# A change to a kernel

A Trainium2 kernel in raw Bass. Each change is traced through the code before it is run; then its result is given, and at the end why.

## The inputs

From the reference program:

~~~python
kernel_name = 'mk_conv_preact_d2_conv_nhwc768_r2_3e757d'
~~~

The reference program's inputs, by name, type and shape:

~~~text
x: float32 [4, 32, 32, 384]
L0_conv_in_proj_w: float32 [384, 384]
L0_conv_conv_w: float32 [192, 1, 3, 3]
L0_conv_conv_b: float32 [192]
L0_conv_x_proj_w: float32 [4, 56, 192]
L0_conv_dt_projs_w: float32 [4, 192, 24]
L0_conv_dt_projs_b: float32 [4, 192]
L0_conv_A_logs: float32 [768, 16]
L0_conv_Ds: float32 [768]
L0_conv_out_norm_g: float32 [192]
L0_conv_out_norm_b: float32 [192]
L0_conv_out_proj_w: float32 [384, 192]
L1_conv_router_w: float32 [4, 384]
L1_conv_router_b: float32 [4]
L1_conv_fc1_w: float32 [4, 96, 384]
L1_conv_fc1_b: float32 [4, 96]
L1_conv_fc2_w: float32 [4, 384, 96]
L1_conv_fc2_b: float32 [4, 384]
~~~

## The kernel

This version passes the check below. Parts that the changes do not touch are left out, as marked.

~~~python
from contextlib import ExitStack
import concourse.bass as bass
from concourse import mybir
F32 = mybir.dt.float32
BF16 = mybir.dt.bfloat16
ALU = mybir.AluOpType
ACT = mybir.ActivationFunctionType
AX_X = mybir.AxisListType.X
P = 128
BATCH = 4
HW = 32
L = HW * HW
C = 384
NC = C // P
DI = 192
HALF = DI - P
N = 16
R = 24
DIRS = 4
KIND = 3
PAIRS = BATCH // 2
TT = L // P
PAD = HW + 2
EXPERTS = 4
HID = 96
BANK = 512
PIECES = 3
PR = 32
UNIT = N
GROUP = 2 * UNIT
GROUPS = PAIRS * 2 * KIND
RING = 4
CROW_RING = 8
HC_RING = 8
LAG = 5
AHEAD = 2
C_AHEAD = 3
PREP = 3
LN2 = 0.693147
LOG_MAX = 80.0
def need(eng, semaphore, value):
    if isinstance(value, int) and value <= 0:
        return
    eng.wait_ge(semaphore, value)
def halves():
    return [slice(q * BANK, (q + 1) * BANK) for q in range(L // BANK)]
def head(nc, d, keep, keep_from):
    with ExitStack() as ctx:
        def sb(name, shape, dt=F32):
            return ctx.enter_context(nc.sbuf_tensor("h_" + name, shape, dt))
        def sem(name):
            return ctx.enter_context(nc.semaphore("h_" + name))
        eye, gavg = keep["eye"], keep["gavg"]
        win = sb("win", [P, NC, C])
        wx = sb("wx", [P, DIRS * KIND, P])
        conv_p = sb("conv_p", [P, KIND, 10])
        xin = sb("xin", [P, 2, TT, C])
        xt = sb("xt", [P, 2, NC, L])
        xn = sb("xn", [P, 2, NC, L])
        xpad = sb("xpad", [P, KIND, PAD, PAD])
        acc = sb("acc", [P, KIND, L])
        xc = sb("xc", [P, KIND, L])
        xct = sb("xct", [P, KIND, L])
        zt = sb("zt", [P, TT, 2 * DI])
        hi = sb("hi", [2 * PR, 2, L], BF16)
        mid = sb("mid", [2 * PR, 2, L], BF16)
        lo = sb("lo", [2 * PR, 2, L], BF16)
        rest = sb("rest", [2 * PR, L])
        dts = sb("dts", [P, 2, L])
        st = sb("st", [P, NC, 2, 6])
        mv = sb("mv", [P, BATCH, NC, 2])
        gmean = sb("gmean", [P, BATCH, NC])
        dev = sb("dev", [P, BATCH, NC])
        chan_var = sb("chan_var", [P, BATCH, NC])
        rstd = sb("rstd", [P, BATCH, NC])
        std = sb("std", [P, BATCH, NC])
        eps = sb("eps", [P, 1])
        big = [ctx.enter_context(nc.psum_tensor(f"h_big{i}", [P, L], F32)) for i in range(2)]
        pz = [ctx.enter_context(nc.psum_tensor(f"h_pz{i}", [P, BANK], F32)) for i in range(2)]
        pst = ctx.enter_context(nc.psum_tensor("h_pst", [P, BANK], F32))
        weights_in = sem("weights_in")
        kept_in = sem("kept_in")
        x_in = [sem(f"x_in{b}") for b in range(BATCH)]
        xt_out = [sem(f"xt_out{b}") for b in range(BATCH)]
# ... lines 85 to 92 stand in the diff
        xpad_ready = sem("xpad_ready")
# ... lines 94 to 100 stand in the diff
        xd_done = sem("xd_done")
        hi_ready = sem("hi_ready")
        rest_ready = sem("rest_ready")
        mid_ready = sem("mid_ready")
        lo_ready = sem("lo_ready")
        bc_out = [sem(f"bc_out{i}") for i in range(2)]
# ... lines 107 to 112 stand in the diff
                sp.dma_start(t[:], src).then_inc(weights_in, 16)
            for b in range(BATCH):
                if b >= 2:
                    sp.wait_ge(turned, NC * (b - 1))
                sp.dma_start(xin[:, b % 2], d["x"][b].rearrange("(t p) c -> p t c", p=P)).then_inc(x_in[b], 16)
            for pair in range(PAIRS):
                for b in (2 * pair, 2 * pair + 1):
                    sp.wait_ge(xt_ready, NC * (b + 1))
                    sp.dma_start(d["xt"][b].rearrange("c p l -> p c l"), xt[:, b % 2]).then_inc(xt_out[b], 16)
                sp.wait_ge(z_ready, TT * (pair + 1))
                sp.dma_start(d["sz"][pair], zt[:]).then_inc(z_out, 16)
                sp.wait_ge(xc_ready, KIND * (pair + 1))
                sp.dma_start(d["u"][pair, 0].rearrange("t p l -> p t l"), xc[:]).then_inc(u_out, 16)
                sp.wait_ge(xct_ready, KIND * (pair + 1))
                sp.dma_start(d["u"][pair, 1].rearrange("t p l -> p t l"), xct[:]).then_inc(u_out, 16)
                for k in range(DIRS):
                    i = xd(pair, k)
                    sp.wait_ge(lo_ready, i + 1)
                    for piece, t in enumerate((hi, mid, lo)):
                        for m in range(2):
                            sp.dma_start(d["bc"][pair, k, m, piece * PR:(piece + 1) * PR], t[m * PR:(m + 1) * PR, i % 2])\
                              .then_inc(bc_out[i % 2], 16)
                    sp.dma_start(d["dts"][pair, k], dts[2 * PR:P, i % 2]).then_inc(bc_out[i % 2], 16)
            for name, src in keep_from.items():
                sp.dma_start(keep[name][:], src).then_inc(kept_in, 16)
            sp.wait_ge(kept_in, 16 * len(keep_from))
            for b in range(BATCH):
                sp.wait_ge(xt_out[b], 16)
            sp.wait_ge(z_out, 16 * PAIRS)
            sp.wait_ge(u_out, 32 * PAIRS)
            for i in range(2):
                sp.wait_ge(bc_out[i], 16 * 7 * PAIRS * DIRS // 2)
# ... lines 145 to 184 stand in the diff
                                mm = pe.matmul(buf[:, q], win[:, c, 0:P], xn[:, kind, c, q], start=(c == 0), stop=(c == NC - 1))
                        else:
                            for b in range(2):
                                for c in range(NC):
# ... lines 189 to 195 stand in the diff
                        for c in range(NC):
                            mm = pe.matmul(pz[i % 2][:, b * DI:(b + 1) * DI], xn[:, b, c, t * P:(t + 1) * P], win[:, c, DI:C],
                                           start=(c == 0), stop=(c == NC - 1))
# ... lines 199 to 283 stand in the diff
            links = [0]
            def link(ins):
                links[0] += 1
# ... lines 287 to 343 stand in the diff
            for pair in range(PAIRS):
                for kind in range(KIND):
                    pool.wait_ge(xc_ready, pair * KIND + kind + 1)
                    need(pool, u_out, 32 * pair)
                    need(pool, xd_done, DIRS * pair)
                    nc.gpsimd.tensor_copy(xct[:, kind].rearrange("p (w h) -> p h w", w=HW),
                                          xc[:, kind].rearrange("p (h w) -> p h w", h=HW)).then_inc(xct_ready, 1)
def scan(nc, d, keep):
    with ExitStack() as ctx:
        def sb(name, shape, dt=F32):
            return ctx.enter_context(nc.sbuf_tensor("s_" + name, shape, dt))
        def sem(name):
            return ctx.enter_context(nc.semaphore("s_" + name))
        eye = keep["eye"]
        bc = sb("bc", [PIECES * PR, 2, 2, L], BF16)
        pick = sb("pick", [PIECES * PR, 2, N * P], BF16)
        dtr = sb("dtr", [2 * PR, 2, L])
        wdt = sb("wdt", [2 * PR, 2, P])
        par = sb("par", [P, 2, N + 3])
        u = sb("u", [P, 2, L])
        amin = sb("amin", [P, 2, N])
        aexp = sb("aexp", [P, 2, N])
        aneg = sb("aneg", [P, 2, N])
        dt_ = sb("dt", [P, 2, L])
        dtu = sb("dtu", [P, 2, L])
        ez = sb("ez", [P, L])
        rz = sb("rz", [P, L])
        lz = sb("lz", [P, L])
        qz = sb("qz", [P, L])
        a = sb("a", [P, RING, L])
        h = sb("h", [P, RING, L])
        hc = sb("hc", [P, HC_RING, L])
        du = sb("du", [P, L])
        crow = sb("crow", [P, CROW_RING, L])
        dsum = sb("dsum", [P, 1])
        yout = sb("yout", [P, L])
        pb = ctx.enter_context(nc.psum_tensor("s_pb", [P, 2, L], F32))
        pc = ctx.enter_context(nc.psum_tensor("s_pc", [P, L], F32))
        py = ctx.enter_context(nc.psum_tensor("s_py", [P, L], F32))
        dt_loads = [sem(f"dt_loads{i}") for i in range(2)]
        loads = [sem(f"loads{i}") for i in range(2)]
        b_row = sem("b_row")
        c_row = sem("c_row")
        crow_ready = sem("crow_ready")
        a_ready = sem("a_ready")
        b_ready = sem("b_ready")
        h_ready = sem("h_ready")
        hc_ready = sem("hc_ready")
        y_added = sem("y_added")
        y_taken = sem("y_taken")
        y_stored = sem("y_stored")
        z_done = sem("z_done")
        z_taken = sem("z_taken")
        e_ready = sem("e_ready")
        l_ready = sem("l_ready")
        q_ready = sem("q_ready")
        s_ready = sem("s_ready")
        s2_ready = sem("s2_ready")
        s3_ready = sem("s3_ready")
        dt_ready = sem("dt_ready")
        dtu_ready = sem("dtu_ready")
        amin_ready = sem("amin_ready")
        aexp_ready = sem("aexp_ready")
        a_neg_ready = sem("a_neg_ready")
        dsum_ready = sem("dsum_ready")
        skip_ready = sem("skip_ready")
        block = ctx.enter_context(nc.Block())
        def groups(eng, body):
            body(0, False)
            with eng.Fori(1, GROUPS - 1) as g:
                body(g, False)
            body(GROUPS - 1, True)
        def prepares(n, s, last):
            return n == PREP and not (last and s == 1)
        def c_steps(j, last):
            s, n = j // UNIT, j % UNIT
            steps = [j + C_AHEAD]
            if not (last and s == 1):
                if n == PREP:
# ... lines 423 to 427 left out
            return [i for i in steps if not (last and i >= GROUP)]
# ... lines 429 to 431 left out
        def _(sp):
            def load(s, rows):
                bc_row, kind, dts_row, par_row, u_row = rows
                for dst, src, arrived in (
# ... lines 436 to 442 left out
                ):
                    sp.dma_start(dst, src.rearrange("a p l -> p (a l)")).then_inc(arrived[s], 16)
            def rows_of(g, s):
                po, kind = g // KIND, g % KIND
                pair, k = po // 2, po % 2 + 2 * s
                return (pair * DIRS + k) * 2, kind, pair * DIRS + k, k * KIND + kind, g
# ... lines 449 to 467 left out
        def _(pe):
            def dt_product(g, s):
                pe.wait_ge(dt_loads[s], (g + 1) * DT_LOADED)
                for q in halves():
                    mm = pe.matmul(pc[:, q], wdt[:, s], dtr[:, s, q], start=True, stop=True)
                mm.then_inc(z_done, 1)
            def add_y(g, j):
# ... lines 475 to 477 left out
                if n == 0:
                    need(pe, y_taken, g)
                for q in halves():
                    mm = pe.matmul(py[:, q], eye[:], hc[:, n % HC_RING, q], start=(n == 0), stop=(n == GROUP - 1))
                mm.then_inc(y_added, 1)
            def spread_c(g, j, last=False):
# ... lines 484 to 487 left out
                need(pe, crow_ready, step)
                if n == PREP + C_AHEAD and not (last and s == 1):
                    pe.wait_ge(z_taken, g * 2 + j // UNIT + 2)
                for q in halves():
                    mm = pe.matmul(pc[:, q], pick[:, s, n * P:(n + 1) * P], bc[:, s, 1, q], start=True, stop=True)
                mm.then_inc(c_row, 1)
            def body(g, last):
                first = isinstance(g, int) and g == 0
                for j in range(GROUP):
                    s, n = j // UNIT, j % UNIT
                    step = g * GROUP + j
                    need(pe, h_ready, step - 1)
                    for q in halves():
                        mm = pe.matmul(pb[:, j % 2, q], pick[:, s, n * P:(n + 1) * P], bc[:, s, 0, q], start=True, stop=True)
                    mm.then_inc(b_row, 1)
                    rows = c_steps(j, last)
                    for c in rows[:-1]:
                        spread_c(g, c, last)
# ... lines 506 to 510 left out
                    if prepares(n, s, last):
# ... lines 512 to 515 left out
                    for c in rows[-1:]:
                        spread_c(g, c, last)
# ... lines 518 to 525 left out
        def _(act):
            def take_z(g, s, unit):
                act.wait_ge(z_done, unit + 1)
                act.wait_ge(dt_loads[s], (g + 1) * DT_LOADED)
                need(act, dt_ready, unit)
                nc.scalar.activation(rz[:], pc[:], ACT.Identity, bias=par[:, s, N:N + 1]).then_inc(z_taken, 1)
# ... lines 532 to 539 left out
            def ln_z(unit):
                act.wait_ge(e_ready, 2 * unit + 2)
                nc.scalar.activation(lz[:], ez[:], ACT.Ln, bias=1.0).then_inc(l_ready, 1)
            def decay(g, j):
# ... lines 544 to 548 left out
                need(act, h_ready, step - RING + 1)
                nc.scalar.activation(a[:, j % RING], dt_[:, s], ACT.Exp, scale=aneg[:, s, n:n + 1]).then_inc(a_ready, 1)
            def take_c(g, j):
                step = g * GROUP + j
                need(act, hc_ready, step - CROW_RING + 1)
                act.wait_ge(c_row, step + 1)
                nc.scalar.copy(crow[:, j % CROW_RING], pc[:]).then_inc(crow_ready, 1)
            def body(g, last):
                for j in range(GROUP):
                    s, n = j // UNIT, j % UNIT
                    rows = c_steps(j, last)
                    for c in rows[:-1]:
                        take_c(g, c)
                    if not (last and j + AHEAD >= GROUP):
# ... lines 563 to 565 left out
                    if last and s == 1:
# ... lines 567 to 586 left out
        def _(dve):
# ... lines 588 to 590 left out
            def softplus_1(unit):
                dve.wait_ge(e_ready, 2 * unit + 2)
                nc.vector.tensor_scalar(qz[:], ez[:], 1.0, -1.0, ALU.add, ALU.add).then_inc(q_ready, 1)
            def softplus_2(unit, s):
                dve.wait_ge(q_ready, unit + 1)
                dve.wait_ge(l_ready, unit + 1)
                nc.vector.tensor_tensor(qz[:], lz[:], qz[:], ALU.subtract).then_inc(s_ready, 1)
                dve.wait_ge(aexp_ready, unit + 1)
                nc.vector.tensor_scalar(aneg[:, s], aexp[:, s], -1.0, None, ALU.mult).then_inc(a_neg_ready, 1)
            def softplus_3(unit):
                dve.wait_ge(s2_ready, unit + 1)
                nc.vector.scalar_tensor_tensor(lz[:], ez[:], LN2, qz[:], ALU.mult, ALU.max).then_inc(s3_ready, 1)
            def softplus_4(unit, s):
                dve.wait_ge(s3_ready, unit + 1)
                nc.vector.scalar_tensor_tensor(dt_[:, s], rz[:], 0.0, lz[:], ALU.max, ALU.add).then_inc(dt_ready, 1)
            def take_y(g):
                dve.wait_ge(y_added, g * GROUP + GROUP)
                dve.wait_ge(skip_ready, g + 1)
                need(dve, y_stored, g * 16)
                nc.vector.tensor_tensor(yout[:], du[:], py[:], ALU.add).then_inc(y_taken, 1)
            def skip_part(g):
                dve.wait_ge(loads[1], (g + 1) * LOADED)
                nc.vector.tensor_tensor(dsum[:], par[:, 1, N + 1:N + 2], par[:, 1, N + 2:N + 3], ALU.add).then_inc(dsum_ready, 1)
                dve.wait_ge(dsum_ready, g + 1)
                need(dve, y_taken, g)
                nc.vector.tensor_scalar(du[:], u[:, 1], dsum[:], None, ALU.mult).then_inc(skip_ready, 1)
            def body(g, last):
                for j in range(GROUP):
# ... lines 619 to 627 left out
                    nc.vector.tensor_tensor(pb[:, j % 2], dtu[:, s], pb[:, j % 2], ALU.mult).then_inc(b_ready, 1)
                    dve.wait_ge(b_ready, step + 1)
                    dve.wait_ge(a_ready, step + 1)
                    need(dve, hc_ready, step - RING + 1)
                    f = flow(s)
                    nc.vector.tensor_tensor_scan(h[:, j % RING, f], a[:, j % RING, f], pb[:, j % 2, f], 0.0, ALU.mult, ALU.add)\
                      .then_inc(h_ready, 1)
                    if last and s == 1:
# ... lines 636 to 655 left out
        def _(pool):
            def add_e(unit):
                pool.wait_ge(s_ready, unit + 1)
                nc.gpsimd.tensor_tensor(qz[:], qz[:], ez[:], ALU.add).then_inc(s2_ready, 1)
            def times_u(g, unit, s):
                pool.wait_ge(loads[s], (g + 1) * LOADED)
                pool.wait_ge(dt_ready, unit + 1)
                nc.gpsimd.tensor_tensor(dtu[:, s], dt_[:, s], u[:, s], ALU.mult).then_inc(dtu_ready, 1)
            def body(g, last):
                for j in range(GROUP):
# ... lines 666 to 669 left out
                    need(pool, y_added, step - HC_RING + 1)
                    nc.gpsimd.tensor_tensor(hc[:, j % HC_RING], h[:, j % RING], crow[:, j % CROW_RING], ALU.mult).then_inc(hc_ready, 1)
                    if last and s == 1:
# ... lines 673 to 680 left out
def tail(nc, d, keep):
    with ExitStack() as ctx:
        def sb(name, shape, dt=F32):
            return ctx.enter_context(nc.sbuf_tensor("t_" + name, shape, dt))
        def sem(name):
            return ctx.enter_context(nc.semaphore("t_" + name))
        eye, gavg, wout, gam, bet, wr, rb, w1, b1, w2, b2, spread, eyeb = (
            keep[k] for k in ("eye", "gavg", "wout", "gam", "bet", "wr", "rb", "w1", "b1", "w2", "b2", "spread", "eyeb"))
# ... lines 689 to 691 left out
        sz = sb("sz", [P, TT, 2, DI])
        gated = sb("gated", [P, TT, KIND, P])
        yg = sb("yg", [P, KIND, L])
        st = sb("st", [P, NC, 2, 6])
# ... lines 696 to 698 left out
        mv = sb("mv", [P, NC, 2])
        gmean = sb("gmean", [P, NC])
        dev = sb("dev", [P, NC])
        chan_var = sb("chan_var", [P, NC])
        std = sb("std", [P, NC])
        rstd = sb("rstd", [P, NC])
        eps = sb("eps", [P, 1])
        xt = sb("xt", [P, NC, L])
        x1 = sb("x1", [P, 2, NC, L])
        xn = sb("xn", [P, 2, NC, L])
# ... lines 709 to 715 left out
        parts = sb("parts", [P, TT, PIECES, PR], BF16)
        combt = sb("combt", [PIECES * PR, L], BF16)
        b2_hi = sb("b2_hi", [PIECES * PR, C], BF16)
        b2_mid = sb("b2_mid", [PIECES * PR, C], BF16)
        b2_rest = sb("b2_rest", [PIECES * PR, C])
        b2_parts = sb("b2_parts", [PIECES * PR, C], BF16)
        hid = sb("hid", [P, NC, L])
        out = sb("out", [P, 4, C])
        big = [ctx.enter_context(nc.psum_tensor(f"t_big{i}", [P, L], F32)) for i in range(2)]
        small = [ctx.enter_context(nc.psum_tensor(f"t_small{i}", [P, BANK], F32)) for i in range(3)]
        stat = ctx.enter_context(nc.psum_tensor("t_stat", [P, BANK], F32))
# ... lines 727 to 741 left out
        stats = sem("stats")
        sums = sem("sums")
        std_ready = sem("std_ready")
        xn_ready = sem("xn_ready")
# ... lines 746 to 758 left out
        def stage(b):
            nxt = b + 1 < BATCH
# ... lines 761 to 767 left out
            steps += [("OP", b + 2, c) for c in range(NC)] if b + 2 < BATCH else []
# ... lines 769 to 773 left out
        for b in range(BATCH):
# ... lines 775 to 777 left out
        def big_of(*step):
            return big[large.index(step) % 2]
        def small_of(*step):
            return small[little.index(step) % 3]
        def emptied(step):
# ... lines 783 to 786 left out
        def _(sp):
            for pair in range(PAIRS):
                at = pair * 2 * KIND
                need(sp, yt_done, TT * pair)
                sp.dma_start(y0[:], d["y_flat"][at:at + KIND].rearrange("t p l -> p t l")).then_inc(y0_in, 16)
                need(sp, sum_ready, KIND * pair)
                sp.dma_start(y1[:], d["y_flat"][at + KIND:at + 2 * KIND].rearrange("t p l -> p t l")).then_inc(y1_in, 16)
                need(sp, gate_ready, pair)
                sp.dma_start(sz[:].rearrange("p t b c -> p t (b c)"), d["sz"][pair]).then_inc(sz_in, 16)
                if pair == 0:
                    for b in range(2):
                        need(sp, x1_ready, NC * b)
                        sp.dma_start(xt[:], d["xt"][b].rearrange("c p l -> p c l")).then_inc(xt_in, 16)
            for b in range(BATCH):
                for t in range(TT):
# ... lines 802 to 804 left out
                    if t == 0 and b + 2 < BATCH:
                        sp.wait_ge(x1_ready, NC * (b + 2))
                        sp.dma_start(xt[:], d["xt"][b + 2].rearrange("c p l -> p c l")).then_inc(xt_in, 16)
            for i in range(4):
                sp.wait_ge(out_stored[i], 16 * BATCH * TT // 4)
        @block.tensor
        def _(pe):
            def y_to_tokens(pair, t):
                if t == 0:
                    pe.wait_ge(sum_ready, KIND * (pair + 1))
                for kind in range(KIND):
                    mm = pe.transpose(small_of("YT", pair, t)[:, kind * P:(kind + 1) * P], y0[:, kind, t * P:(t + 1) * P], eye[:])
                mm.then_inc(yt_done, 1)
            def gated_back(pair, kind):
                pe.wait_ge(gate_ready, pair + 1)
                for t in range(TT):
                    mm = pe.transpose(big_of("BK", pair, kind)[:, t * P:(t + 1) * P], gated[:, t, kind], eye[:])
                mm.then_inc(back_done, 1)
            def out_proj(b, c):
# ... lines 824 to 826 left out
                for q in halves():
                    buf = big_of("OP", b, c)[:, q]
                    pe.matmul(buf, wout[:, 0, c * P:(c + 1) * P], yg[:, o, q], start=True, stop=False)
                    mm = pe.matmul(buf, wout[r, 1, c * P:(c + 1) * P], yg[r, 2, q], start=False, stop=True)
                mm.then_inc(op_done, 1)
            def average(b, step):
                pe.wait_ge(stats, 2 * b + step + 1)
                need(pe, lg_ready, b)
                for co in range(NC):
                    for ci in range(NC):
                        rhs = mv[:, ci, 0:1] if step == 0 else chan_var[:, ci:ci + 1]
                        col = step * NC + co
                        mm = pe.matmul(stat[:, col:col + 1], gavg[:, ci * NC + co], rhs, start=(ci == 0), stop=(ci == NC - 1))
                mm.then_inc(sums, 1)
            def logits(b):
                pe.wait_ge(xn_ready, b + 1)
                for t in range(TT):
                    for c in range(NC):
                        mm = pe.matmul(stat[:, 64 + t * EXPERTS:64 + (t + 1) * EXPERTS], xn[:, b % 2, c, t * P:(t + 1) * P], wr[:, c],
                                       start=(c == 0), stop=(c == NC - 1))
                mm.then_inc(lg_done, 1)
            def first_layer(b, j):
                for q in halves():
                    for c in range(NC):
                        mm = pe.matmul(big_of("F1", b, j)[:, q], w1[:, c, j * P:(j + 1) * P], xn[:, b % 2, c, q],
                                       start=(c == 0), stop=(c == NC - 1))
                mm.then_inc(f1_done, 1)
            def turn_weights(b):
                pe.wait_ge(comb_ready, b + 1)
                buf = small_of("CT", b)[:].bitcast(BF16)
                for t in range(TT):
                    mm = pe.transpose(buf[0:PIECES * PR, t * P:(t + 1) * P], parts[:, t].rearrange("p a r -> p (a r)"), eyeb[:])
                mm.then_inc(ct_done, 1)
            def spread_weights(b, j):
                pe.wait_ge(small_taken, little.index(("CT", b)) + 1)
                for q in halves():
                    mm = pe.matmul(big_of("SP", b, j)[:, q], spread[:, j * P:(j + 1) * P], combt[0:PR, q], start=True, stop=True)
                mm.then_inc(sp_done, 1)
            def second_layer(b, t):
# ... lines 866 to 873 left out
                for c in range(NC):
                    mm = pe.matmul(ps[:, c * P:(c + 1) * P], x1[:, b % 2, c, tok], eye[:], start=False, stop=(c == NC - 1),
                                   skip_group_check=True)
                mm.then_inc(f2_done, 1)
# ... lines 878 to 880 left out
            for step in order:
                if step in large and large.index(step) >= 2:
                    pe.wait_ge(*emptied(large[large.index(step) - 2]))
# ... lines 884 to 887 left out
        def _(act):
            def take_yt(pair):
                for t in range(TT):
                    act.wait_ge(yt_done, pair * TT + t + 1)
                    need(act, gate_ready, pair)
                    src = small_of("YT", pair, t)
                    nc.scalar.copy(yt[:, t, :, 0:P], src[:, 0:2 * P].rearrange("p (b c) -> p b c", b=2))
                    nc.scalar.copy(yt[:, t, :, P:DI], src[:, 2 * P:3 * P].rearrange("p (b c) -> p b c", b=2)).then_inc(small_taken, 1)
            def root_ln(pair):
                act.wait_ge(ln_stat, pair + 1)
                nc.scalar.activation(ln_r[:], ln_mv[:, :, :, 1], ACT.Sqrt, bias=eps[:]).then_inc(ln_std, 1)
            def take_back(pair):
                need(act, op_done, 2 * NC * pair)
                for kind in range(KIND):
                    act.wait_ge(back_done, pair * KIND + kind + 1)
                    nc.scalar.copy(yg[:, kind], big_of("BK", pair, kind)[:]).then_inc(yg_ready, 1)
            def root(b):
                act.wait_ge(sums, 2 * b + 2)
                nc.scalar.activation(std[:], stat[:, NC:2 * NC], ACT.Sqrt, bias=eps[:]).then_inc(std_ready, 1)
# ... lines 907 to 909 left out
            def gelu(b, j):
                act.wait_ge(f1_done, NC * b + j + 1)
                if j == 0:
                    need(act, f2_done, TT * b)
                nc.scalar.activation(hid[:, j], big_of("F1", b, j)[:], ACT.Gelu, bias=b1[:, j:j + 1]).then_inc(gelu_ready, 1)
            def take_weights(b):
                act.wait_ge(ct_done, b + 1)
                nc.scalar.copy(combt[:], small_of("CT", b)[0:PIECES * PR].bitcast(BF16)).then_inc(small_taken, 1)
            def take_out(b):
                for t in range(TT):
                    i = b * TT + t
                    act.wait_ge(f2_done, i + 1)
                    need(act, out_stored[i % 4], 16 * (i // 4))
# ... lines 923 to 964 left out
        def _(dve):
            chain = ctx.enter_context(nc.semaphore("t_chain"))
            links = [0]
            def link(ins):
                links[0] += 1
                ins.then_inc(chain, 1)
                dve.wait_ge(chain, links[0])
            V = nc.vector
            def ln_stats(pair):
                for t in range(TT):
                    dve.wait_ge(small_taken, little.index(("YT", pair, t)) + 1)
                    for b in range(2):
                        last = V.bn_stats(ln_st[:, t, b], yt[:, t, b])
                link(last)
                for t in range(TT):
                    for b in range(2):
                        last = V.bn_aggr(ln_mv[:, t, b], ln_st[:, t, b])
                last.then_inc(ln_stat, 1)
            def ln_apply(pair):
# ... lines 984 to 986 left out
                for t in range(TT):
                    for b in range(2):
                        last = V.tensor_scalar(yt[:, t, b], yt[:, t, b], ln_mv[:, t, b, 0:1], ln_r[:, t, b:b + 1], ALU.subtract, ALU.mult)
                last.then_inc(yln, 1)
            def residual(b, c):
# ... lines 992 to 996 left out
                for h, q in enumerate(halves()):
                    last = V.bn_stats(st[:, c, h], x1[:, b % 2, c, q])
                link(last)
                last = V.bn_aggr(mv[:, c], st[:, c].rearrange("p a s -> p (a s)"))
# ... lines 1001 to 1009 left out
            def normalise(b):
                dve.wait_ge(std_ready, b + 1)
                link(V.reciprocal(rstd[:], std[:]))
                need(dve, f1_done, NC * (b - 1))
                for c in range(NC):
                    last = V.tensor_scalar(xn[:, b % 2, c], x1[:, b % 2, c], gmean[:, c:c + 1], rstd[:, c:c + 1], ALU.subtract, ALU.mult)
                last.then_inc(xn_ready, 1)
# ... lines 1017 to 1092 left out
def kept(nc, ctx, d):
    def sb(name, shape, dt=F32):
        return ctx.enter_context(nc.sbuf_tensor("k_" + name, shape, dt))
    keep = dict(
        eye=sb("eye", [P, P]), eyeb=sb("eyeb", [P, P], BF16), gavg=sb("gavg", [P, NC * NC, P]),
# ... lines 1098 to 1110 left out
    dts = scratch("dts", (PAIRS, DIRS, 2 * PR, L))
# ... lines 1112 to 1116 left out
        xt=scratch("xt", (BATCH, NC, P, L)), sz=scratch("sz", (PAIRS, P, TT, 2 * DI)),
# ... lines 1118 to 1136 left out
    wx = np.zeros((DIRS, KIND, P, P), f)
    xw = a["L0_conv_x_proj_w"]
    for kind in range(KIND):
# ... lines 1140 to 1155 left out
    for kind in range(KIND):
# ... lines 1157 to 1214 left out
~~~

## The check

Each version is built for the chip and then run in the instruction-level simulator with its race detector on. The run must end, and the outputs must be finite and agree with the reference within bounds. A version can fail by a data race, a semaphore race, a deadlock, NaN or inf, wrong values, a read of memory that it has not written, or a refusal by the build. The simulator fills memory that was never written with NaN and refuses most reads of bytes that still belong to an earlier tile. The race detector takes semaphore waits and drains, with what follows from them, as order. Queue order serves between TensorE's matmuls and transposes, except in the row-tile case below; on another engine it does not order a compute instruction's write after an earlier compute instruction's read, whatever the distance. It also counts as data races, when nothing orders them, two engines on one PSUM bank and 32-partition quadrant, reads included; two matmuls from different row tiles of one tiling mode into one bank and quadrant; and two Pool instructions in which different Q7 cores both read or both write the same 16 partitions, the cores being counted from each operand's start partition. A wait on an engine's compute instruction covers its earlier compute instructions. Most reads of SBUF or PSUM bytes last written under another tensor's name are refused, padding included.

## Change 1, to the kernel above

~~~diff
--- before.py
+++ after.py
@@ -85,8 +85,10 @@
         borders = sem("borders")
         turned = sem("turned")
         xt_ready = sem("xt_ready")
-        stats = sem("stats")
-        sums = sem("sums")
+        chan_stats = sem("chan_stats")
+        mean_sums = sem("mean_sums")
+        var_stats = sem("var_stats")
+        var_sums = sem("var_sums")
         std_ready = sem("std_ready")
         xn_ready = sem("xn_ready")
         xh_done = sem("xh_done")
@@ -94,7 +96,7 @@
         z_done = sem("z_done")
         z_ready = sem("z_ready")
         z_out = sem("z_out")
-        conv_step = sem("conv_step")
+        convolved = [sem(f"convolved{kind}") for kind in range(KIND)]
         xc_ready = sem("xc_ready")
         xct_ready = sem("xct_ready")
         u_out = sem("u_out")
@@ -107,6 +109,21 @@
         block = ctx.enter_context(nc.Block())
         def xd(pair, k):
             return pair * DIRS + k
+        def use_t(b, c):
+            return b * NC + c if b < 3 else b * NC + c + KIND
+        def use_x(pair, kind):
+            return 3 * NC + kind if pair == 0 else BATCH * NC + KIND + kind
+        def use_p(pair, k):
+            return BATCH * NC + PAIRS * KIND + xd(pair, k)
+        emptied = {}
+        for b in range(BATCH):
+            for c in range(NC):
+                emptied[use_t(b, c)] = (xt_ready, b * NC + c + 1)
+        for pair in range(PAIRS):
+            for kind in range(KIND):
+                emptied[use_x(pair, kind)] = (xpad_ready, pair * KIND + kind + 1)
+            for k in range(DIRS):
+                emptied[use_p(pair, k)] = (rest_ready, xd(pair, k) + 1)
         @block.sync
         def _(sp):
             for t, src in ((eye, d["eye"]), (win, d["win"]), (gavg, d["gavg"]), (wx, d["wx"]), (conv_p, d["conv_p"])):
@@ -145,40 +162,30 @@
         @block.tensor
         def _(pe):
             pe.wait_ge(weights_in, 16 * 5)
-            def transposes(pair):
-                for b in (2 * pair, 2 * pair + 1):
-                    pe.wait_ge(x_in[b], 16)
-                    for c in range(NC):
-                        i = b * NC + c
-                        if b % 2 == 0 and c < 2:
-                            if pair:
-                                pe.wait_ge(xpad_ready, KIND * pair)
-                        else:
-                            pe.wait_ge(xt_ready, i - 1)
-                        for t in range(TT):
-                            mm = pe.transpose(big[i % 2][:, t * P:(t + 1) * P], xin[:, b % 2, t, c * P:(c + 1) * P], eye[:])
-                        mm.then_inc(turned, 1)
-            def group_stats(pair):
-                for b in (2 * pair, 2 * pair + 1):
-                    for step, src in ((0, mv), (1, chan_var)):
-                        pe.wait_ge(stats, 2 * b + step + 1)
-                        for co in range(NC):
-                            for ci in range(NC):
-                                rhs = mv[:, b, ci, 0:1] if step == 0 else chan_var[:, b, ci:ci + 1]
-                                col = (b * 2 + step) * NC + co
-                                mm = pe.matmul(pst[:, col:col + 1], gavg[:, ci * NC + co], rhs,
-                                               start=(ci == 0), stop=(ci == NC - 1))
-                        mm.then_inc(sums, 1)
-            def in_proj(pair):
+            def big_for(use):
+                if use >= 2:
+                    pe.wait_ge(*emptied[use - 2])
+                return big[use % 2]
+            def transposes(b):
+                pe.wait_ge(x_in[b], 16)
+                for c in range(NC):
+                    buf = big_for(use_t(b, c))
+                    for t in range(TT):
+                        mm = pe.transpose(buf[:, t * P:(t + 1) * P], xin[:, b % 2, t, c * P:(c + 1) * P], eye[:])
+                    mm.then_inc(turned, 1)
+            def averages(b, step):
+                pe.wait_ge((chan_stats, var_stats)[step], b + 1)
+                for co in range(NC):
+                    for ci in range(NC):
+                        rhs = mv[:, b, ci, 0:1] if step == 0 else chan_var[:, b, ci:ci + 1]
+                        col = (b * 2 + step) * NC + co
+                        mm = pe.matmul(pst[:, col:col + 1], gavg[:, ci * NC + co], rhs,
+                                       start=(ci == 0), stop=(ci == NC - 1))
+                mm.then_inc((mean_sums, var_sums)[step], 1)
+            def in_proj_x(pair):
                 pe.wait_ge(xn_ready, 2 * (pair + 1))
-                pe.wait_ge(xt_ready, NC * 2 * (pair + 1))
-                if pair:
-                    pe.wait_ge(rest_ready, DIRS * pair)
                 for kind in range(KIND):
-                    i = pair * KIND + kind
-                    buf = big[kind % 2]
-                    if kind == 2:
-                        pe.wait_ge(xpad_ready, i - 1)
+                    buf = big_for(use_x(pair, kind))
                     for q in halves():
                         if kind < 2:
                             for c in range(NC):
@@ -189,7 +196,8 @@
                                     mm = pe.matmul(buf[b * HALF:(b + 1) * HALF, q], win[:, c, P:DI], xn[:, b, c, q],
                                                    start=(c == 0), stop=(c == NC - 1))
                     mm.then_inc(xh_done, 1)
-                for t in range(TT):
+            def in_proj_z(pair, tiles):
+                for t in tiles:
                     i = pair * TT + t
                     need(pe, z_ready, i - 1)
                     for b in range(2):
@@ -199,85 +207,115 @@
                     mm.then_inc(z_done, 1)
             def x_proj(pair):
                 for k in range(DIRS):
-                    i = xd(pair, k)
                     src = xct if k % 2 else xc
-                    need(pe, xct_ready if k % 2 else xc_ready, KIND * (pair + 1))
-                    if k < 2:
-                        pe.wait_ge(xt_ready, NC * 2 * min(pair + 2, PAIRS))
-                        pe.wait_ge(xpad_ready, KIND * (pair + 1))
-                    else:
-                        pe.wait_ge(rest_ready, i - 1)
+                    pe.wait_ge(xct_ready if k % 2 else xc_ready, KIND * (pair + 1))
+                    buf = big_for(use_p(pair, k))
                     for q in halves():
                         for t in range(KIND):
-                            mm = pe.matmul(big[k % 2][:, q], wx[:, k * KIND + t], src[:, t, q], start=(t == 0), stop=(t == KIND - 1))
+                            mm = pe.matmul(buf[:, q], wx[:, k * KIND + t], src[:, t, q], start=(t == 0), stop=(t == KIND - 1))
                     mm.then_inc(xd_done, 1)
             transposes(0)
-            group_stats(0)
-            in_proj(0)
             transposes(1)
-            group_stats(1)
+            for b in range(2):
+                averages(b, 0)
+                averages(b, 1)
+            transposes(2)
+            in_proj_x(0)
+            transposes(3)
+            in_proj_z(0, range(0, 4))
+            averages(2, 0)
+            in_proj_z(0, range(4, 6))
+            averages(2, 1)
+            averages(3, 0)
+            in_proj_z(0, range(6, TT))
+            averages(3, 1)
+            in_proj_x(1)
             x_proj(0)
-            in_proj(1)
+            in_proj_z(1, range(0, 4))
             x_proj(1)
+            in_proj_z(1, range(4, TT))
         @block.scalar
         def _(act):
-            def copy_xt(pair):
-                for b in (2 * pair, 2 * pair + 1):
-                    for c in range(NC):
-                        i = b * NC + c
-                        act.wait_ge(turned, i + 1)
-                        if b >= 2:
-                            act.wait_ge(xt_out[b - 2], 16)
-                            act.wait_ge(xn_ready, b - 1)
-                        nc.scalar.copy(xt[:, b % 2, c], big[i % 2][:]).then_inc(xt_ready, 1)
-            def root(pair):
-                for b in (2 * pair, 2 * pair + 1):
-                    act.wait_ge(sums, 2 * b + 2)
-                    nc.scalar.activation(std[:, b], pst[:, (b * 2 + 1) * NC:(b * 2 + 2) * NC], ACT.Sqrt,
-                                         bias=eps[:]).then_inc(std_ready, 1)
+            def copy_xt(b):
+                for c in range(NC):
+                    act.wait_ge(turned, b * NC + c + 1)
+                    if b >= 2:
+                        act.wait_ge(xt_out[b - 2], 16)
+                        act.wait_ge(xn_ready, b - 1)
+                    nc.scalar.copy(xt[:, b % 2, c], big[use_t(b, c) % 2][:]).then_inc(xt_ready, 1)
+            def root(b):
+                act.wait_ge(var_sums, b + 1)
+                nc.scalar.activation(std[:, b], pst[:, (b * 2 + 1) * NC:(b * 2 + 2) * NC], ACT.Sqrt,
+                                     bias=eps[:]).then_inc(std_ready, 1)
             def fill_xpad(pair):
                 act.wait_ge(borders, 1)
                 for kind in range(KIND):
                     act.wait_ge(xh_done, pair * KIND + kind + 1)
-                    need(act, conv_step, pair * KIND * 9)
-                    nc.scalar.copy(xpad[:, kind, 1:HW + 1, 1:HW + 1], big[kind % 2][:].rearrange("p (h w) -> p h w", h=HW))\
-                      .then_inc(xpad_ready, 1)
-            def silu_z(pair):
-                for t in range(TT):
+                    need(act, convolved[kind], pair * 9)
+                    nc.scalar.copy(xpad[:, kind, 1:HW + 1, 1:HW + 1],
+                                   big[use_x(pair, kind) % 2][:].rearrange("p (h w) -> p h w", h=HW)).then_inc(xpad_ready, 1)
+            def silu_z(pair, tiles):
+                for t in tiles:
                     i = pair * TT + t
                     act.wait_ge(z_done, i + 1)
                     need(act, z_out, 16 * pair)
                     nc.scalar.activation(zt[:, t], pz[i % 2][:, 0:2 * DI], ACT.Silu).then_inc(z_ready, 1)
-            def silu_conv(pair):
-                for kind in range(KIND):
-                    act.wait_ge(conv_step, (pair * KIND + kind + 1) * 9)
-                    need(act, u_out, 32 * pair)
-                    need(act, xct_ready, KIND * pair)
-                    need(act, xd_done, DIRS * pair)
-                    nc.scalar.activation(xc[:, kind], acc[:, kind], ACT.Silu, bias=conv_p[:, kind, 9:10]).then_inc(xc_ready, 1)
-            def split(pair):
-                for k in range(DIRS):
-                    i = xd(pair, k)
-                    src = big[k % 2]
-                    act.wait_ge(xd_done, i + 1)
-                    need(act, bc_out[i % 2], 16 * 7 * (i // 2))
-                    nc.scalar.copy(dts[2 * PR:P, i % 2], src[2 * PR:P, :])
-                    nc.scalar.copy(hi[:, i % 2], src[0:2 * PR, :]).then_inc(hi_ready, 1)
-                    act.wait_ge(rest_ready, i + 1)
-                    nc.scalar.copy(mid[:, i % 2], rest[:]).then_inc(mid_ready, 1)
+            def silu_conv(pair, kind):
+                act.wait_ge(convolved[kind], (pair + 1) * 9)
+                need(act, u_out, 32 * pair)
+                need(act, xct_ready, KIND * pair)
+                need(act, xd_done, DIRS * pair)
+                nc.scalar.activation(xc[:, kind], acc[:, kind], ACT.Silu, bias=conv_p[:, kind, 9:10]).then_inc(xc_ready, 1)
+            def split(pair, k):
+                i = xd(pair, k)
+                src = big[use_p(pair, k) % 2]
+                act.wait_ge(xd_done, i + 1)
+                need(act, bc_out[i % 2], 16 * 7 * (i // 2))
+                nc.scalar.copy(dts[2 * PR:P, i % 2], src[2 * PR:P, :])
+                nc.scalar.copy(hi[:, i % 2], src[0:2 * PR, :]).then_inc(hi_ready, 1)
+                act.wait_ge(rest_ready, i + 1)
+                nc.scalar.copy(mid[:, i % 2], rest[:]).then_inc(mid_ready, 1)
             act.wait_ge(weights_in, 16 * 5)
             copy_xt(0)
+            copy_xt(1)
             root(0)
+            root(1)
+            copy_xt(2)
             fill_xpad(0)
-            silu_z(0)
-            copy_xt(1)
-            silu_conv(0)
-            root(1)
-            split(0)
+            copy_xt(3)
+            silu_z(0, range(0, 4))
+            silu_conv(0, 0)
+            silu_z(0, range(4, 6))
+            silu_conv(0, 1)
+            silu_z(0, range(6, TT))
+            root(2)
+            root(3)
+            silu_conv(0, 2)
             fill_xpad(1)
-            silu_z(1)
-            silu_conv(1)
-            split(1)
+            for k in range(DIRS):
+                split(0, k)
+            silu_z(1, range(0, 2))
+            silu_conv(1, 0)
+            silu_z(1, range(2, 4))
+            silu_conv(1, 1)
+            silu_conv(1, 2)
+            for k in range(3):
+                split(1, k)
+            silu_z(1, range(4, 5))
+            split(1, 3)
+            silu_z(1, range(5, TT))
+        def convolve(eng, pair, kind):
+            eng.wait_ge(xpad_ready, pair * KIND + kind + 1)
+            need(eng, xc_ready, KIND * pair)
+            out = acc[:, kind].rearrange("p (h w) -> p h w", h=HW)
+            for tap in range(9):
+                view = xpad[:, kind, tap // 3:tap // 3 + HW, tap % 3:tap % 3 + HW]
+                w = conv_p[:, kind, tap:tap + 1]
+                if tap == 0:
+                    eng.tensor_scalar(out, view, w, None, ALU.mult).then_inc(convolved[kind], 1)
+                else:
+                    eng.wait_ge(convolved[kind], pair * 9 + tap)
+                    eng.scalar_tensor_tensor(out, view, w, out, ALU.mult, ALU.add).then_inc(convolved[kind], 1)
         @block.vector
         def _(dve):
             chain = ctx.enter_context(nc.semaphore("h_chain"))
@@ -287,57 +325,62 @@
                 ins.then_inc(chain, 1)
                 dve.wait_ge(chain, links[0])
             link(nc.vector.memset(eps[:], 1e-5))
-            def normalise(pair):
-                for b in (2 * pair, 2 * pair + 1):
-                    for c in range(NC):
-                        dve.wait_ge(xt_ready, b * NC + c + 1)
-                        for h, q in enumerate(halves()):
-                            last = nc.vector.bn_stats(st[:, c, h], xt[:, b % 2, c, q])
-                        link(last)
-                        last = nc.vector.bn_aggr(mv[:, b, c], st[:, c].rearrange("p a s -> p (a s)"))
-                    last.then_inc(stats, 1)
-                    dve.wait_ge(stats, 2 * b + 1)
-                    dve.wait_ge(sums, 2 * b + 1)
-                    link(nc.vector.tensor_copy(gmean[:, b], pst[:, b * 2 * NC:(b * 2 + 1) * NC]))
-                    link(nc.vector.tensor_tensor(dev[:, b], mv[:, b, :, 0], gmean[:, b], ALU.subtract))
-                    link(nc.vector.tensor_tensor(dev[:, b], dev[:, b], dev[:, b], ALU.mult))
-                    nc.vector.tensor_tensor(chan_var[:, b], mv[:, b, :, 1], dev[:, b], ALU.add).then_inc(stats, 1)
-                    dve.wait_ge(std_ready, b + 1)
-                    link(nc.vector.reciprocal(rstd[:, b], std[:, b]))
-                    need(dve, z_done, TT * pair)
-                    for c in range(NC):
-                        last = nc.vector.tensor_scalar(xn[:, b % 2, c], xt[:, b % 2, c], gmean[:, b, c:c + 1],
-                                                       rstd[:, b, c:c + 1], ALU.subtract, ALU.mult)
-                    last.then_inc(xn_ready, 1)
-            def convolve(pair):
-                for kind in range(KIND):
-                    dve.wait_ge(xpad_ready, pair * KIND + kind + 1)
-                    need(dve, xc_ready, KIND * pair)
-                    out = acc[:, kind].rearrange("p (h w) -> p h w", h=HW)
-                    for tap in range(9):
-                        view = xpad[:, kind, tap // 3:tap // 3 + HW, tap % 3:tap % 3 + HW]
-                        w = conv_p[:, kind, tap:tap + 1]
-                        at = (pair * KIND + kind) * 9 + tap
-                        if tap == 0:
-                            nc.vector.tensor_scalar(out, view, w, None, ALU.mult).then_inc(conv_step, 1)
-                        else:
-                            dve.wait_ge(conv_step, at)
-                            nc.vector.scalar_tensor_tensor(out, view, w, out, ALU.mult, ALU.add).then_inc(conv_step, 1)
-            def split(pair):
-                for k in range(DIRS):
-                    i = xd(pair, k)
-                    dve.wait_ge(hi_ready, i + 1)
-                    need(dve, lo_ready, i)
-                    nc.vector.tensor_tensor(rest[:], big[k % 2][0:2 * PR, :], hi[:, i % 2], ALU.subtract).then_inc(rest_ready, 1)
-                    dve.wait_ge(mid_ready, i + 1)
-                    nc.vector.tensor_tensor(lo[:, i % 2], rest[:], mid[:, i % 2], ALU.subtract).then_inc(lo_ready, 1)
+            def channel_stats(b):
+                for c in range(NC):
+                    dve.wait_ge(xt_ready, b * NC + c + 1)
+                    for h, q in enumerate(halves()):
+                        last = nc.vector.bn_stats(st[:, c, h], xt[:, b % 2, c, q])
+                    link(last)
+                    last = nc.vector.bn_aggr(mv[:, b, c], st[:, c].rearrange("p a s -> p (a s)"))
+                last.then_inc(chan_stats, 1)
+            def about_group(b):
+                dve.wait_ge(chan_stats, b + 1)
+                dve.wait_ge(mean_sums, b + 1)
+                link(nc.vector.tensor_copy(gmean[:, b], pst[:, b * 2 * NC:(b * 2 + 1) * NC]))
+                link(nc.vector.tensor_tensor(dev[:, b], mv[:, b, :, 0], gmean[:, b], ALU.subtract))
+                link(nc.vector.tensor_tensor(dev[:, b], dev[:, b], dev[:, b], ALU.mult))
+                nc.vector.tensor_tensor(chan_var[:, b], mv[:, b, :, 1], dev[:, b], ALU.add).then_inc(var_stats, 1)
+            def normalise(b):
+                dve.wait_ge(std_ready, b + 1)
+                link(nc.vector.reciprocal(rstd[:, b], std[:, b]))
+                need(dve, z_done, TT * (b // 2))
+                for c in range(NC):
+                    last = nc.vector.tensor_scalar(xn[:, b % 2, c], xt[:, b % 2, c], gmean[:, b, c:c + 1],
+                                                   rstd[:, b, c:c + 1], ALU.subtract, ALU.mult)
+                last.then_inc(xn_ready, 1)
+            def split(pair, k):
+                i = xd(pair, k)
+                dve.wait_ge(hi_ready, i + 1)
+                need(dve, lo_ready, i)
+                nc.vector.tensor_tensor(rest[:], big[use_p(pair, k) % 2][0:2 * PR, :], hi[:, i % 2], ALU.subtract)\
+                  .then_inc(rest_ready, 1)
+                dve.wait_ge(mid_ready, i + 1)
+                nc.vector.tensor_tensor(lo[:, i % 2], rest[:], mid[:, i % 2], ALU.subtract).then_inc(lo_ready, 1)
             dve.wait_ge(weights_in, 16 * 5)
+            channel_stats(0)
+            about_group(0)
+            channel_stats(1)
+            about_group(1)
             normalise(0)
-            convolve(0)
             normalise(1)
-            split(0)
-            convolve(1)
-            split(1)
+            channel_stats(2)
+            convolve(dve, 0, 0)
+            channel_stats(3)
+            about_group(2)
+            convolve(dve, 0, 1)
+            about_group(3)
+            convolve(dve, 0, 2)
+            normalise(2)
+            normalise(3)
+            convolve(dve, 1, 0)
+            split(0, 0)
+            split(0, 1)
+            convolve(dve, 1, 1)
+            split(0, 2)
+            split(0, 3)
+            convolve(dve, 1, 2)
+            for k in range(DIRS):
+                split(1, k)
         @block.gpsimd
         def _(pool):
             nc.gpsimd.memset(xpad[:], 0.0).then_inc(borders, 1)
~~~

### Trace

1. The diff, in order.
   - Semaphores: `stats`/`sums` become `chan_stats`, `mean_sums`, `var_stats`, `var_sums`. `conv_step` becomes `convolved[0..2]`.
   - Helpers: `use_t`, `use_x`, `use_p` and the table `emptied` number the uses of `big[0]`, `big[1]`.
   - PE: `transposes`, `averages`, `in_proj_x`, `in_proj_z` and `x_proj` are split up and reordered. They touch `big`, `pst` and `pz`.
   - ACT: `copy_xt`, `root`, `silu_z`, `silu_conv` and `split` are split up and reordered.
   - DVE: `normalise` becomes `channel_stats`, `about_group` and `normalise`, interleaved with `convolve` and `split`.
   - The sync queue's body is not changed, and no buffer is added.

2. Do the use numbers follow PE's program order? `use_t` gives 0–2, 3–5, 6–8 for b=0..2, and 12–14 for b=3. `use_x(0)` gives 9–11 and `use_x(1)` 15–17. `use_p` gives 12+6+i = 18–25. PE runs T0, T1, T2, X0, T3, X1, P0, P1, which is 0 to 25 in order. The numbering holds.

3. Does `emptied[use - 2]` cover every reader of the buffer?
   - Use 2 waits `xt_ready >= 1`, use 9 waits `xt_ready >= 8`, use 12 waits `xpad_ready >= 2`, and use 18 (`big[0]`) waits for use 16, `xpad_ready >= 5`.
   - Use 20 waits `rest_ready >= 1`. DVE's subtraction waits `hi_ready`, whose instruction follows the `dts` copy on ACT, so both ACT reads are covered too.
   - ACT makes the `xt_ready` and `xpad_ready` increments in index order, so the counts are exact.

4. Do the convolution counts hold? For each kind, tap 0 takes the count to `pair*9 + 1`, and tap t waits `pair*9 + t`. `silu_conv` waits `(pair+1)*9`, and the refill of `xpad` waits `convolved[kind] >= 9`. Every tap runs on DVE with its own legal operands, so this closes.

5. Next is `pst`, a tensor of BANK fp32 columns, that is, one bank of 2 KiB. PE writes it in `averages`, DVE reads it in `about_group`, and ACT reads it in `root`. For b=0 the chain runs as follows.
   - `averages(0,0)` raises `mean_sums` to 1, and DVE copies `gmean`.
   - After that copy, `var_stats` reaches 1 and `averages(0,1)` may write.
   - `var_sums` then reaches 1 and ACT's `root(0)` reads columns 3–5.
   - Each link here carries a wait.

6. What holds `averages(1,0)` behind `root(0)`? Its only wait is `pe.wait_ge((chan_stats, var_stats)[step], b + 1)`, here `chan_stats >= 2`. That increment comes from `channel_stats(1)`, which DVE runs straight after `about_group(0)`.
   - `channel_stats(1)` waits only `xt_ready` 4 to 6, besides its own chain.
   - ACT makes those in `copy_xt(1)`, which stands before `root(0)` in ACT's list. They say nothing of `root(0)`.
   - `dve.wait_ge(std_ready, b + 1)` now sits in `normalise(0)`, after `about_group(1)`.
   - In the old order, `normalise` for b=0 waited `std_ready >= 1` before the statistics of b=1 were made, and that ordered the pair.

   PE's write of columns 6–8 and ACT's read of columns 3–5 therefore lie in one bank, on all four quadrants, with no order between them.

7. Do the disjoint columns excuse it? The Trainium skill's PSUM page says that two engines on one bank and quadrant collide even at disjoint columns, and that reads count. The check counts the same. DVE's `gmean` copy for b=1 waits `mean_sums >= 2`, and it is likewise unordered with `root(0)`. So is `averages(1,1)`.

8. The second half, b=2 and b=3: `root(2)` follows `silu_z(0, range(6, TT))`, whose `z_done` 8 comes after `averages(3,0)` on PE. That pair is ordered. `averages(3,1)` waits `var_stats >= 4`, which does not depend on `root(2)`, and `about_group(3)`'s read is also unordered with `root(2)`. The same gap stands there.

9. Could a list order block? The late ACT order is the place to test. `split(1,2)` has i = 6 and waits `bc_out[0] >= 16*7*3 = 336`.
   - i=0 and i=2 give 224, each through seven stores. The rest must come from i=4, in pair 1.
   - For pair 1 the sync queue first runs `sp.wait_ge(z_ready, TT * (pair + 1))`, that is 16.
   - Before `split(1,2)` ACT has raised `z_ready` to 8 + 4 = 12. The other four come from `silu_z(1, range(4, 5))` and `silu_z(1, range(5, TT))`, both later on ACT.

   ACT waits for the store and the queue waits for ACT: a cycle at the end of `head`. The old list ran all of `silu_z(1)` before the splits.

10. The remaining order, briefly. `in_proj_z(0, 4..6)` needs `z_ready` 3 and 4, and the tiles before it supply them. `averages(2,0)` needs `chan_stats >= 3`, from `channel_stats(2)`. `in_proj_x(1)` needs `xn_ready >= 4`, after `normalise(3)`. `copy_xt(3)` needs `xt_out[1]`, stored before the queue's `z_ready` wait. All of these are met.

11. Weighing. Two faults stand. The `pst` conflict between `root(0)` and `averages(1,0)` has no ordering wait on any schedule and is met early, in the first pair's statistics. The cycle through `bc_out`, `z_ready` and ACT is also certain but comes only near the end of `head`. A detector that follows waits should report the bank conflict before the run reaches the cycle. If conflicts were reported only on overlap in time, the hang would be what shows. The forecast is a data race.

Verdict before the run: it fails with a data race (chance of passing: 2 in 100).

### Result

The version failed with a data race.

~~~text
PsumBankConflict: PSUM bank conflict (core 0): PE WRITE(h_pst) and the earlier Activation READ(h_pst) both use PSUM bank 6, partitions 0-31, and nothing orders them: the earlier instruction is Activation instruction #7 and engine PE is only synchronized with Activation instructions through #6.
Prior Instruction I-606 : ACT Activation wait:S[h_var_sums]>=1 out=[dt.float32@h_std_set:[[12, 128], [1, 3]]] in=[dt.float32@h_pst_set+3:[[512, 128], [1, 3]], dt.float32@h_eps_set:[[1, 128], [1, 1]], 1, 0] func=ActivationFunctionType.Sqrt  update:S[h_std_ready]++1
Current Instruction I-245 :  PE Matmult wait:S[h_chan_stats]>=2 out=[dt.float32@h_pst_set+6:[[512, 128], [1, 1]]] in=[dt.float32@h_mv_set+6:[[24, 128], [1, 1]], dt.float32@k_gavg_set:[[1152, 128], [1, 128]]] start_tensor_calc=True stop_tensor_calc=False tile_size=(128, 128) tile_position=(0, 0) 
~~~

## Trying a fix

Step 6 found it: `wait:S[h_chan_stats]>=2` is `averages(1, 0)`, writing `h_pst_set+6`; `h_std_ready` marks `root(0)`, instruction #7 on bank 6. PE needs `std_ready >= b`; `root(2)` must then precede the late tiles. Steps 8 and 9's faults are mended too.

~~~diff
--- before.py
+++ after.py
@@ -176,4 +176,5 @@
             def averages(b, step):
                 pe.wait_ge((chan_stats, var_stats)[step], b + 1)
+                need(pe, std_ready, b)
                 for co in range(NC):
                     for ci in range(NC):
@@ -288,6 +289,6 @@
             silu_z(0, range(4, 6))
             silu_conv(0, 1)
+            root(2)
             silu_z(0, range(6, TT))
-            root(2)
             root(3)
             silu_conv(0, 2)
@@ -300,9 +301,9 @@
             silu_conv(1, 1)
             silu_conv(1, 2)
-            for k in range(3):
+            for k in range(2):
                 split(1, k)
-            silu_z(1, range(4, 5))
-            split(1, 3)
-            silu_z(1, range(5, TT))
+            silu_z(1, range(4, TT))
+            for k in range(2, DIRS):
+                split(1, k)
         def convolve(eng, pair, kind):
             eng.wait_ge(xpad_ready, pair * KIND + kind + 1)
~~~

Each batch's averages now follow the previous root, which also orders the DVE copies. `root(2)` needs `averages(2, 1)` only, so `averages(3, 0)` can proceed. `x_proj(1)` needs `rest_ready` 6 at most, supplied by two splits; the remaining z tiles then bring `z_ready` to 16 before `split(1, 2)` waits for its stores. Both cycles are open. The risk is a further fault hidden behind the first, in code not yet reached. Chance of passing: 88 in 100.

The patched version passed the check.

The pass confirms the three hunks together, including the new ACT list. It does not show the hang of step 9 by itself, since no run tested that hunk alone, and the patched version was not run on a chip. The patch cures the conflict. The wait is redundant at `step == 1`, where step 0 already supplied it. Given up are, among others, the overlap of `averages(1, 0)` with `root(0)` and the placing of the last four z tiles of pair 1 after `split(1, 2)`, one of them before `split(1, 3)` and three behind it.

## Why change 1 failed

The deciding rule is the check's, and the Trainium skill's PSUM page agrees: two engines on one bank and quadrant collide, reads and disjoint columns included.

Before the change, DVE waited `dve.wait_ge(std_ready, b + 1)` ahead of the next batch's statistics, and so held PE behind ACT's read.

A chip would be exposed too: that page says the hardware does not arbitrate, raises `PSUM_COLLISION`, and mostly returns wrong data to colliding reads. Whether these two short accesses overlap in time is not run.

The trace in hindsight. Steps 5 to 7 decided it, and they hold. The result settles step 11's doubt whether the conflict would be reported on order alone and before the hang. Step 9's cycle recounts correctly from the code, but that hang was not run. The patched version lacks it, since ACT now takes every remaining z tile before `split(1, 2)`. Step 8's gap was likewise not run separately. The same PE wait closes it, and it can be met only because `root(2)` moved ahead of the last z tiles of pair 0: with `root(2)` left behind them, ACT would have waited for `z_done` 7, while PE waited for `root(2)` in `averages(3, 0)`, ahead of that tile.

To carry over. When a per-item routine is split and interleaved across items, list the waits that its old order supplied, and check each PSUM bank and quadrant that two of PE, ACT and DVE touch for a read or write of another item that nothing orders, even at other columns. Before restoring such a wait, walk the lists of all engines and queues that it can hold for a cycle.
